# A change to a kernel

A Trainium2 kernel in raw Bass. Each change is traced through the code before it is run; then its result is given, and at the end why.

## The inputs

From the reference program:

~~~python
kernel_name = 'mk_metaformer_d2_conv_nhwc256_r4_8f92ba'
~~~

The reference program's inputs, by name, type and shape:

~~~text
x: float32 [4, 16, 16, 64]
L0_conv_Wq: float32 [64, 64]
L0_conv_Wk: float32 [64, 64]
L0_conv_Wv: float32 [64, 64]
L0_conv_w_lr: float32 [64]
L0_conv_w_forget: float32 [64]
L0_conv_w_eta: float32 [64]
L0_conv_w1_0: float32 [64, 128]
L0_conv_w2_0: float32 [128, 64]
L0_conv_w1_1: float32 [64, 128]
L0_conv_w2_1: float32 [128, 64]
L0_ffn_Wr: float32 [64, 8]
L0_ffn_br: float32 [8]
L0_ffn_ln_g: float32 [8, 64]
L0_ffn_ln_b: float32 [8, 64]
L0_ffn_W1: float32 [8, 64, 256]
L0_ffn_b1: float32 [8, 256]
L0_ffn_W2: float32 [8, 256, 64]
L0_ffn_b2: float32 [8, 64]
L1_conv_w1: float32 [1, 1, 64, 16]
L1_conv_b1: float32 [1, 1, 1, 16]
L1_conv_w2: float32 [3, 3, 64, 16]
L1_conv_b2: float32 [1, 1, 1, 16]
L1_conv_w3: float32 [1, 1, 64, 1]
L1_conv_b3: float32 [1, 1, 1, 1]
L1_ffn_U_i: float32 [64, 64]
L1_ffn_V_i: float32 [64, 64]
L1_ffn_b_i: float32 [64]
L1_ffn_U_f: float32 [64, 64]
L1_ffn_V_f: float32 [64, 64]
L1_ffn_b_f: float32 [64]
L1_ffn_U_c: float32 [64, 64]
L1_ffn_V_c: float32 [64, 64]
L1_ffn_b_c: float32 [64]
L1_ffn_U_o: float32 [64, 64]
L1_ffn_V_o: float32 [64, 64]
L1_ffn_b_o: float32 [64]
~~~

## The kernel

This version passes the check below. Parts that the changes do not touch are left out, as marked.

~~~python
from contextlib import ExitStack
import concourse.bass as bass
from concourse import mybir
import numpy as np
F32 = mybir.dt.float32
ALU = mybir.AluOpType
ACT = mybir.ActivationFunctionType
AX = mybir.AxisListType.X
B, T, C, D = 4, 16, 16, 64
DE = 128
NTOK = B * T * C
NT = NTOK // 128
E, H, HC = 8, 256, 2
W = 16
S = W * W
PADW = W + 2
KAPPA = 0.044715
RT2PI = float(np.sqrt(2.0 / np.pi))
CH = 16
TB = B * C
FILL, FILL_N = 3, 512
# ... lines 22 to 27 stand in the diff
def mid(ap, n):
    return bass.AP(ap.tensor, ap.offset, [ap.ap[0], [0, n], *ap.ap[1:]])
def build(nc, i_, out):
    with ExitStack() as ctx:
        def sb(name, shape):
            return ctx.enter_context(nc.sbuf_tensor(name, shape, F32))
        names = {}
        def sem(name):
            if name not in names:
                names[name] = ctx.enter_context(nc.semaphore(name))
            return names[name]
        bk = ctx.enter_context(nc.psum_tensor("bk", [128, 8, 512], F32))
        consts = sb("consts", [128, 268])
        ident = consts[:, 0:128]
        mj = consts[:, 128:192].rearrange("p (a c) -> p a c", a=2)
        mg = consts[:, 192:256]
        mb = consts[:, 256:260]
        ml = consts[:, 260:268]
# ... lines 46 to 77 left out
        qkv2 = sb("qkv2", [128, NT, 2])
        xnT = sb("xnT", [128, NTOK])
        gS = sb("gS", [3, NTOK])
        gsum = sb("gsum", [3, B * T])
        glin = sb("glin", [3, B * T])
        gat = sb("gat", [128, 3, T * B])
        alpha2 = sb("alpha2", [128, T * B])
# ... lines 85 to 92 stand in the diff
        QV = sb("QV", [128, NT, 2 * D])
        qq = sb("qq", [128, NTOK])
        big = sb("big", [128, E * HC * NTOK // 2])
        kblk = big[:, 0:1024]
        vneg = big[:, 1024:2048]
        gram = big[:, 2048:3072].rearrange("p (t c) -> p t c", t=T)
        ktokP = big[:, 3072:5120].rearrange("p (n b d) -> p n b d", n=NT, b=B)
        mem = sb("mem", [128, 5 * B * 2 * DE])
        def part(base, n, k):
            return mem[:, base:base + n * k].rearrange("p (n k) -> p n k", n=n)
        WB = B * 2 * DE
# ... lines 104 to 122 stand in the diff
        g0F = KK[:, :, :].rearrange("p n c -> p (n c)")
        g1F = QV[:, :, :].rearrange("p n c -> p (n c)")
        h1F = qksq[:, :, :].rearrange("p n c -> p (n c)")
        XT = KK
        x2A = sb("x2A", [128, NTOK])
        t1T = sb("t1T", [128, NTOK])
        L = sb("L", [128, NT, E])
# ... lines 130 to 141 left out
        hT = big[:, :].rearrange("p (e c n) -> p e c n", e=E, c=HC)
# ... lines 143 to 165 left out
        cs = bk[0:D, 4, 0:6 * B].rearrange("p (n b k) -> p n b k", n=2, b=B)
        warm = sb("warm", [1, 2])
        idle = ctx.enter_context(nc.sbuf_tensor("idle", [128, 128 + FILL_N], mybir.dt.bfloat16))
# ... lines 169 to 190 left out
        def _(pool):
            nc.gpsimd.memset(idle[:, :], 0.0)
            nc.gpsimd.memset(xnT[:, :], 0.0).then_inc(sem("idle"), 1)
            nc.gpsimd.memset(pads[:, :, :], 0.0)
# ... lines 195 to 199 left out
            def k_rows(n):
                nc.gpsimd.tensor_tensor(ktokP[:, n, :, :], mid(KK[:, n, 0:D], B), wide(mb, D), ALU.mult).then_inc(sem("ktok"), 1)
            by_row = "p w (a c) -> p w a c"
# ... lines 203 to 208 left out
            nc.gpsimd.tensor_tensor(Q[:, 2:4, :].rearrange(by_row, a=2), Ps[0][:, 2:4, :].rearrange(by_row, a=2),
                                    mid(wide(alpha1[:, 0, :], 128), 2), ALU.mult).then_inc(sem("Q1"), 1)
            nc.gpsimd.tensor_tensor(Q[:, 0:2, :].rearrange(by_row, a=B), Ps[0][:, 0:2, :].rearrange(by_row, a=B),
                                    mid(wide(alpha2[:, 0:B], D), 2), ALU.mult).then_inc(sem("Q2"), 1)
            for n in range(1, NT):
                k_rows(n)
            for t in range(1, T):
                old, new = Ps[(t - 1) % 2], Ps[t % 2]
# ... lines 217 to 222 stand in the diff
                                        mid(wide(alpha1[:, t, :], 128), 2), ALU.mult).then_inc(sem("S1"), 1)
# ... lines 224 to 236 stand in the diff
            pool.wait_ge(sem("ld_w1"), 48)
            nc.gpsimd.tensor_tensor(w1g[0:D, :, :], w1[0:D, :, :], wide(lng[:, :], H), ALU.mult).then_inc(sem("w1g"), 1)
            pool.wait_ge(sem("f_y"), 2)
            pool.wait_ge(sem("w1g"), 1)
            nc.gpsimd.memset(W3, 0.0).then_inc(sem("zeros3"), 1)
# ... lines 242 to 250 stand in the diff
            pe.wait_ge(sem("ln"), 1)
            for n in range(NT):
                ins = nc.tensor.transpose(bk[0:D, n // 4, (n % 4) * 128:(n % 4 + 1) * 128], xn[:, n, :], ident)
                if n % 4 == 3:
                    ins.then_inc(sem("xnT_ps"), 1)
            pe.wait_ge(sem("ld_a"), 48)
            pe.wait_ge(sem("xnT"), 2)
# ... lines 258 to 268 left out
            for n in range(NT):
                ins = nc.tensor.transpose(bk[:, n // 4, (n % 4) * 128:(n % 4 + 1) * 128], KK[:, n, :], ident)
# ... lines 271 to 274 left out
            for g in range(3):
                ins = nc.tensor.matmul(bk[:, 2, g * B * T:(g + 1) * B * T], gsel[:, g, :], glin[:, :], start=True, stop=True)
            ins.then_inc(sem("gate_ps"), 1)
            pe.wait_ge(sem("QV"), 1)
            for n in range(NT):
                ins = nc.tensor.transpose(bk[:, 4 + n // 4, (n % 4) * 128:(n % 4 + 1) * 128], QV[:, n, :], ident)
                if n % 4 == 3:
# ... lines 282 to 328 stand in the diff
                    for k in range(1, T):
                        n = (k - 1) // 2
                        ins = nc.tensor.matmul(bk[:, 6 - k // 8, (k % 8) * TB:(k % 8 + 1) * TB], kblk[:, n * 128:(n + 1) * 128],
                                               kblk[:, k * TB:(k + 1) * TB], start=True, stop=True)
                        if k % 8 == 7:
                            ins.then_inc(sem("gram_ps"), 1)
                pe.wait_ge(sem("h1T"), t + 1)
# ... lines 336 to 407 stand in the diff
            grad_w10(T - 1)
            busy(AFTER[0], 0)
            pe.wait_ge(sem("qq"), 2)
            pe.wait_ge(sem("FW"), 1)
            for n in range(2):
                nc.tensor.matmul(bk[:, 2 + n, :], FS[:, L1A, :], qq[:, n * 512:(n + 1) * 512], start=True,
# ... lines 414 to 418 left out
            for n in range(2):
                pe.wait_ge(sem("f_h1"), n + 1)
                nc.tensor.matmul(bk[:, 6 + n, :], FS[:, L1B, :], h1F[:, n * 512:(n + 1) * 512], start=True,
# ... lines 422 to 443 left out
            busy(AFTER[1], 7)
            pe.wait_ge(sem("XT"), 1)
            for n in range(NT):
                ins = nc.tensor.transpose(bk[:, 2 + n // 4, (n % 4) * 128:(n % 4 + 1) * 128], XT[:, n, :], ident)
# ... lines 448 to 469 left out
            def down_proj(g):
                hf, e = g // E, g % E
                if e == 0:
                    nc.tensor.matmul(bk[0:D, 2 + hf, :], b2[:, :], W8T[:, hf * 512:(hf + 1) * 512], start=True, stop=False,
                                     skip_group_check=True)
                pe.wait_ge(sem("hw"), g + 1)
                for c in range(HC):
                    ins = nc.tensor.matmul(bk[c * D:(c + 1) * D, 2 + hf, :], w2[:, e, c, :], hT[:, e, c, :],
                                           start=(e == 0 and c == 1), stop=(e == E - 1), skip_group_check=True)
# ... lines 479 to 489 left out
            for n in range(NT):
                ins = nc.tensor.transpose(bk[0:E, n // 4, (n % 4) * 128:(n % 4 + 1) * 128], W8[:, n, :], ident)
# ... lines 492 to 508 left out
            busy(AFTER[5], 0)
            pe.wait_ge(sem("ln"), 2)
            for n in range(NT):
                ins = nc.tensor.transpose(bk[0:D, 4 + n // 4, (n % 4) * 128:(n % 4 + 1) * 128], xn[:, n, :], ident)
# ... lines 513 to 520 left out
            def taps(bank, kind, src, first, last):
                for k in range(9):
                    ins = nc.tensor.matmul(bk[:, bank, 0:S], cw[:, kind, k, :], src[:, k // 3:k // 3 + W, k % 3:k % 3 + W],
                                           start=(first and k == 0), stop=(last and k == 8), skip_group_check=True)
                return ins
            busy(AFTER[6], 0)
# ... lines 527 to 537 left out
            for g in range(2):
                pe.wait_ge(sem("rz"), g + 1)
                for c in range(2):
                    ins = nc.tensor.transpose(bk[:, 2 + g, c * 128:(c + 1) * 128], rz[g][:, c * 128:(c + 1) * 128], ident)
                ins.then_inc(sem("A3_ps"), 1)
            busy(AFTER[7], 0)
            pe.wait_ge(sem("ln"), 3)
            for n in range(NT):
                ins = nc.tensor.transpose(bk[0:D, 4 + n // 4, (n % 4) * 128:(n % 4 + 1) * 128], xn[:, n, :], ident)
# ... lines 547 to 551 left out
            def inputs_part(chunk, g):
                k, row = gate_at[g]
                nc.tensor.matmul(bk[row:row + D, 2 * (chunk % 2) + k, 0:CH * B], lu[:, g, :], t3T[:, chunk * CH:(chunk + 1) * CH, :],
                                 start=True, stop=False, skip_group_check=True)
            def recurrent(s, g):
                k, row = gate_at[g]
                c = s % CH * B
                return nc.tensor.matmul(bk[row:row + D, 2 * (s // CH % 2) + k, c:c + B], lvh[:, g, :], hist[:, s, :],
                                        start=False, stop=True, skip_group_check=True)
# ... lines 561 to 563 left out
            for s in range(S):
# ... lines 565 to 572 left out
                for _ in range(fills if s + 1 < S else 0):
                    nc.tensor.matmul(bk[0:D, 5, 0:FILL_N], idle[:, 0:D], idle[:, 128:128 + FILL_N], start=True, stop=True)
            pe.wait_ge(sem("h_new"), S + 1)
            for n in range(NT):
                b, c = n // 2, n % 2
                ins = nc.tensor.transpose(bk[:, 7, n * D:(n + 1) * D], hist[0:D, 1 + c * 128:1 + (c + 1) * 128, b], ident[0:D, 0:D])
            ins.then_inc(sem("hs_ps"), 1)
        @block.scalar
        def _(act):
# ... lines 582 to 589 left out
            for n in range(2):
                act.wait_ge(sem("xnT_ps"), n + 1)
                nc.scalar.copy(xnT[0:D, n * 512:(n + 1) * 512], bk[0:D, n, :]).then_inc(sem("xnT"), 1)
# ... lines 593 to 597 left out
            table(ACT.Gelu_apprx_tanh)
            for n in range(2):
                act.wait_ge(sem("glog"), n + 1)
                nc.scalar.activation(gS[:, n * 512:(n + 1) * 512], bk[0:3, 2 + n, :], ACT.Tanh, scale=0.5).then_inc(sem("gS"), 1)
            for n in range(2):
                act.wait_ge(sem("v_ps"), n + 1)
                nc.scalar.mul(vneg[:, n * 512:(n + 1) * 512], bk[:, 6 + n, :], -1.0).then_inc(sem("vneg"), 1)
            for n in range(2):
                act.wait_ge(sem("qqT_ps"), n + 1)
                nc.scalar.copy(qq[:, :].rearrange("p (b t c) -> p t b c", b=B, t=T)[:, 8 * n:8 * n + 8, :, :],
# ... lines 608 to 642 stand in the diff
                        act.wait_ge(sem("p11"), t)
                    act.wait_ge(sem("Q1"), t + 1)
                    for p in range(2):
                        c = slice(p * 128, (p + 1) * 128)
                        ins = nc.scalar.activation(R[:, 2:4, c], Ps[par][:, 2:4, c], ACT.Copy, scale=beta1[:, t + 1, p:p + 1])
                    ins.then_inc(sem("R1"), 1)
            for n in range(2):
                act.wait_ge(sem("f_a0"), n + 1)
                nc.scalar.activation(g0F[:, n * 512:(n + 1) * 512], bk[:, 2 + n, :], ACT.Gelu_apprx_tanh, scale=1.0 / B).then_inc(sem("f_g0"), 1)
            for n in range(2):
                act.wait_ge(sem("f_a1"), n + 1)
                nc.scalar.activation(g1F[:, n * 512:(n + 1) * 512], bk[:, 6 + n, :], ACT.Gelu_apprx_tanh, scale=1.0 / B).then_inc(sem("f_g1"), 1)
            table(ACT.Sqrt)
            for k, dst in enumerate((c1a, c1b, c1a)):
                act.wait_ge(sem("c1_ps"), k + 1)
                nc.scalar.copy(dst[:, :], bk[0:D + 1, 2 + k % 2, 0:D + 1]).then_inc(sem("c1"), 1)
                if k == 0:
                    act.wait_ge(sem("w1row_ps"), 1)
                    act.wait_ge(sem("w1g"), 1)
                    nc.scalar.copy(w1g[D:D + 1, :, :].rearrange("p (k n) h -> p k (n h)", k=4), bk[64:65, 4:8, :]).then_inc(sem("w1row"), 1)
# ... lines 663 to 665 left out
            for n in range(2):
                act.wait_ge(sem("XT_ps"), n + 1)
                nc.scalar.copy(x2A[0:D, n * 512:(n + 1) * 512], bk[0:D, 2 + n, :]).then_inc(sem("x2A"), 1)
# ... lines 669 to 675 left out
            nc.scalar.activation(p1[:, :], md[:, :], ACT.Tanh, scale=0.5).then_inc(sem("p12"), 1)
# ... lines 677 to 679 left out
            for n in range(2):
                nc.scalar.copy(W8T[:, n * 512:(n + 1) * 512], bk[0:E, n, :]).then_inc(sem("W8T"), 1)
# ... lines 682 to 685 left out
            for n in range(2):
                act.wait_ge(sem("xcT_ps"), n + 1)
                nc.scalar.copy(xcT[0:D, n * 512:(n + 1) * 512], bk[0:D, 4 + n, :]).then_inc(sem("xcT"), 1)
# ... lines 689 to 699 left out
            for s in range(S):
                cols = slice(s % CH * B, (s % CH + 1) * B)
                bank = 2 * (s // CH % 2)
                act.wait_ge(sem("gates_ig"), s + 1)
                nc.scalar.activation(gp[:, :, 0:2], wide(bk[0:D, bank, cols], 2), ACT.Tanh)
                nc.scalar.activation(bk[0:D, 6, 1:3 * B:3], bk[D:2 * D, bank, cols], ACT.Tanh, scale=0.5).then_inc(sem("in_gate"), 1)
                act.wait_ge(sem("gate_o"), s + 1)
                nc.scalar.activation(og[:, :], bk[0:D, bank + 1, cols], ACT.Tanh, scale=0.5)
                act.wait_ge(sem("c_new"), s + 1)
                nc.scalar.activation(bk[0:D, 6, 16:16 + B], cs[:, s % 2, :, 2], ACT.Tanh, scale=0.5).then_inc(sem("tanh_c"), 1)
        @block.vector
        def _(dve):
            links, norms = [0], [0]
            def link(ins):
                links[0] += 1
                ins.then_inc(sem("dve"), 1)
                dve.wait_ge(sem("dve"), links[0])
            def own_step(ins):
                links[0] += 1
                ins.then_inc(sem("dve"), 1)
                return links[0]
            def newton(y, v, tmp):
                link(nc.vector.tensor_tensor(tmp, y, y, ALU.mult))
                link(nc.vector.scalar_tensor_tensor(tmp, tmp, -0.5, v, ALU.mult, ALU.mult))
                link(nc.vector.scalar_tensor_tensor(y, tmp, 1.5, y, ALU.add, ALU.mult))
            def rstd():
                norms[0] += 1
                dve.wait_ge(sem("std"), norms[0])
                link(nc.vector.reciprocal(sd[:, :], sd[:, :]))
                newton(sd[:, :], rs[:, :], nt[:, 0:NT])
            def norm(src, dst, eps, signal):
                for n in range(NT):
                    ins = nc.vector.bn_stats(bst[:, n, :], src[:, n, :])
                link(ins)
                for n in range(NT):
                    ins = nc.vector.bn_aggr(mv[:, n, :], bst[:, n, :])
                link(ins)
                nc.vector.tensor_scalar(rs[:, :], mv[:, :, 1], eps, None, ALU.add).then_inc(sem("var"), 1)
                nc.vector.tensor_tensor(xc[:, :, :], src, wide(mv[:, :, 0], D), ALU.subtract)
                rstd()
                ins = nc.vector.tensor_tensor(dst, xc[:, :, :], wide(sd[:, :], D), ALU.mult)
# ... lines 741 to 746 left out
            link(nc.vector.tensor_reduce(qkr[:, :, :], qksq[:, :, :].rearrange("p n (a c) -> p n a c", a=2), AX, ALU.add))
            nc.vector.tensor_scalar(qkv2[:, :, :], qkr[:, :, :], 1e-24, None, ALU.max).then_inc(sem("qk_sq"), 1)
            dve.wait_ge(sem("qk_n"), 1)
            link(nc.vector.reciprocal(qkr[:, :, :], qkr[:, :, :]))
            newton(qkr[:, :, :], qkv2[:, :, :], nt[:, :].rearrange("p (n a) -> p n a", a=2))
            qk = bk[:, 4:6, :].rearrange("p k (n c) -> p k n c", n=4)
            def unit(dst, a):
                return nc.vector.tensor_tensor(dst.rearrange("p (k n) c -> p k n c", n=4), qk[:, :, :, a * D:(a + 1) * D],
                                               wide(qkr[:, :, a].rearrange("p (k n) -> p k n", n=4), D), ALU.mult)
# ... lines 756 to 760 left out
            for n in range(2):
                dve.wait_ge(sem("kkT_ps"), n + 1)
                nc.vector.tensor_tensor(kblk[:, n * 512:(n + 1) * 512].rearrange("p (t a c) -> p t a c", t=8, a=2),
                                        bk[:, n, :].rearrange("p (t a c) -> p t a c", t=8, a=2), mid(mj, 8),
                                        ALU.mult).then_inc(sem("kblk"), 1)
            dve.wait_ge(sem("ld_g"), 32)
            dve.wait_ge(sem("gS"), 2)
            link(nc.vector.tensor_reduce(gsum[:, :], gS[:, :].rearrange("p (s c) -> p s c", c=C), AX, ALU.add))
            nc.vector.tensor_scalar(glin[:, :], gsum[:, :], gaff[:, 0:1], gaff[:, 1:2], ALU.mult, ALU.add).then_inc(sem("glin"), 1)
            dve.wait_ge(sem("gate_ps"), 1)
# ... lines 771 to 784 stand in the diff
            def new_weights(t, w, signal):
                return nc.vector.tensor_tensor(Ps[t % 2][:, w, :], Q[:, w, :], bk[:, from_bank[w], lo[w]:lo[w] + 256],
# ... lines 787 to 808 stand in the diff
                        nc.vector.tensor_tensor(gram[:, 8 * n + first:8 * n + 8, :],
                                                bk[:, 6 - n, first * TB:].rearrange("p (t c) -> p t c", c=TB), mid(mg, 8 - first),
# ... lines 811 to 849 stand in the diff
            dve.wait_ge(sem("dw21"), T)
            new_weights(T, L2B, "p21")
            dve.wait_ge(sem("Q1"), T)
            dve.wait_ge(sem("dw11"), T)
            new_weights(T, L1B, "p11")
            dve.wait_ge(sem("dw10"), T)
            new_weights(T, L1A, "p10")
            dve.wait_ge(sem("p10"), T)
            PT = Ps[T % 2]
            link(nc.vector.tensor_tensor(FS[:, :, :], PT[:, :, 0:128], PT[:, :, 128:256], ALU.add))
            nc.vector.tensor_tensor(FW20[:, :, :], mid(FS[:, L2A, 0:D], 2), mid(FS[:, L2A, D:2 * D], 2), ALU.add)
            link(nc.vector.tensor_tensor(FW21[:, :], FS[:, L2B, 0:D], FS[:, L2B, D:2 * D], ALU.add))
# ... lines 862 to 865 left out
            nc.vector.tensor_scalar(sc0[:, :, 1:D], mid(w3[:, 0:D - 1], NT), 1.0, None, ALU.add)
# ... lines 867 to 871 left out
            for n in range(2):
# ... lines 873 to 875 left out
                link(ins)
            link(norm(xs[:, :, :], XT[:, :, D:2 * D], 1e-5, None))
            link(nc.vector.tensor_tensor(st[:, :], sd[:, :], sd[:, :], ALU.mult))
            link(nc.vector.tensor_tensor(rs[:, :], mv[:, :, 1], st[:, :], ALU.mult))
            nc.vector.tensor_scalar(rs[:, :], rs[:, :], 1e-5, None, ALU.add).then_inc(sem("var"), 1)
            rstd()
            nc.vector.tensor_tensor(XT[:, :, 0:D], XT[:, :, D:2 * D], wide(sd[:, :], D), ALU.mult).then_inc(sem("XT"), 1)
# ... lines 883 to 886 left out
            link(nc.vector.tensor_tensor(L[:, :, :], bk[:, 0, 0:NT * E].rearrange("p (n e) -> p n e", n=NT), mid(br[:, :], NT), ALU.add))
            def first_max(src, m, pick):
                link(nc.vector.tensor_reduce(m[:, :], src[:, :, :], AX, ALU.max))
                link(nc.vector.tensor_tensor(eq[:, :, :], src[:, :, :], wide(m[:, :], E), ALU.is_equal))
                flat = "p n e -> p (n e)"
                link(nc.vector.tensor_tensor_scan(cum[:, :, :].rearrange(flat), notfirst[:, :], eq[:, :, :].rearrange(flat),
                                                  0.0, ALU.mult, ALU.add))
                link(nc.vector.scalar_tensor_tensor(pick[:, :, :], cum[:, :, :], 1.0, eq[:, :, :], ALU.is_equal, ALU.mult))
            first_max(L, m1, pick1)
            link(nc.vector.scalar_tensor_tensor(L2[:, :, :], pick1[:, :, :], -3.0e38, L[:, :, :], ALU.mult, ALU.add))
            first_max(L2, m2, pick2)
            nc.vector.tensor_tensor(md[:, :], m1[:, :], m2[:, :], ALU.subtract).then_inc(sem("md"), 1)
            dve.wait_ge(sem("p12"), 1)
            nc.vector.tensor_scalar(p2[:, :], p1[:, :], -0.5, 0.5, ALU.mult, ALU.add)
            link(nc.vector.tensor_scalar(p1[:, :], p1[:, :], 0.5, 0.5, ALU.mult, ALU.add))
            link(nc.vector.tensor_tensor(pick1[:, :, :], pick1[:, :, :], wide(p1[:, :], E), ALU.mult))
            link(nc.vector.tensor_tensor(pick2[:, :, :], pick2[:, :, :], wide(p2[:, :], E), ALU.mult))
            nc.vector.tensor_tensor(W8[:, :, :], pick1[:, :, :], pick2[:, :, :], ALU.add).then_inc(sem("W8"), 1)
            nc.vector.tensor_tensor(fold[:, :], ident[:, 0:D], ident[:, D:2 * D], ALU.add)
            link(nc.vector.tensor_tensor(pick3[:, :], ident[:, 0:E], ident[:, 32:32 + E], ALU.add))
            link(nc.vector.tensor_tensor(pick3[:, :], pick3[:, :], ident[:, 64:64 + E], ALU.add))
            nc.vector.tensor_copy(sel.rearrange("p (e m) -> p e m", e=E), wide(pick3[:, :], 128)).then_inc(sem("sel"), 1)
# ... lines 909 to 915 left out
            def split(n):
                cols = slice(n * 512, (n + 1) * 512)
                dve.wait_ge(sem("W8T"), n + 1)
                link(nc.vector.tensor_copy(W3[0:E, cols], W8T[:, cols]))
                link(nc.vector.tensor_tensor(rest[32:32 + E, cols], W8T[:, cols], W3[0:E, cols], ALU.subtract))
                link(nc.vector.tensor_copy(W3[32:32 + E, cols], rest[32:32 + E, cols]))
                nc.vector.tensor_tensor(W3[64:64 + E, cols], rest[32:32 + E, cols], W3[32:32 + E, cols],
                                        ALU.subtract).then_inc(sem("W3"), 1)
            split(0)
            def add_back(hf):
                dve.wait_ge(sem("back"), hf + 1)
                link(nc.vector.tensor_tensor(xs[:, 4 * hf:4 * hf + 4, :], xs[:, 4 * hf:4 * hf + 4, :],
                                             bk[:, 2 + hf, 0:4 * D].rearrange("p (n d) -> p n d", n=4), ALU.add))
            for g in range(2 * E):
                dve.wait_ge(sem("hT"), (g + 1) * HC)
                dve.wait_ge(sem("spread"), g + 1)
                nc.vector.tensor_tensor(hT[:, g % E, :, :], hT[:, g % E, :, :], mid(bk[:, g % 2, :], HC), ALU.mult).then_inc(sem("hw"), 1)
# ... lines 933 to 944 left out
            for k, (need, bank) in enumerate(((1, 0), (2, 0), (3, 1))):
                dve.wait_ge(sem("z_ps"), need)
                nc.vector.tensor_scalar(inner(zim[bank]), bk[:, bank, 0:S].rearrange("p (y x) -> p y x", x=W), cb2[:, 0:1], None,
                                        ALU.add).then_inc(sem("z"), 1)
            for g in range(2):
# ... lines 950 to 953 left out
                link(ins)
            link(nc.vector.tensor_tensor(prod[:, :, 1:D + 1], A3[:, :, :], mid(w3[:, :], NT), ALU.mult))
            link(nc.vector.tensor_reduce(st[:, :], prod[:, :, 1:D + 1], AX, ALU.add))
            link(nc.vector.tensor_scalar(prod[:, :, 0:1], wide(st[:, :], 1), -1.0, b3n[:, 0:1], ALU.mult, ALU.add))
# ... lines 958 to 989 left out
def layouts(a):
# ... lines 991 to 995 left out
    half = np.arange(128) // 64
# ... lines 997 to 1005 left out
    lr = -0.1 * 2.0 / (C * D)
# ... lines 1007 to 1030 left out
    for q in range(B):
        lo, hi = w2[0:32], w2[32:64]
# ... lines 1033 to 1062 left out
~~~

## The check

Each version is built for the chip and then run in the instruction-level simulator with its race detector on. The run must end, and the outputs must be finite and agree with the reference within bounds. A version can fail by a data race, a semaphore race, a deadlock, NaN or inf, wrong values, a read of memory that it has not written, or a refusal by the build. The simulator fills memory that was never written with NaN and refuses most reads of bytes that still belong to an earlier tile.

## Change 1, to the kernel above

~~~diff
--- before.py
+++ after.py
@@ -22,6 +22,7 @@
 LEAD = 6
 AFTER = (8, 14, 10, 4, 0, 20, 4, 28)
 L2B, L1B, L2A, L1A = range(4)
+GAPS = (0, 0, 0, 0, 0, 0, 0)
 SQ = float(np.sqrt(3.0 * RT2PI * KAPPA))
 def wide(ap, n):
     return bass.AP(ap.tensor, ap.offset, [*ap.ap, [0, n]])
@@ -85,8 +86,9 @@
         beta2 = sb("beta2", [128, T * B])
         alpha1 = sb("alpha1", [128, T, 2])
         beta1 = sb("beta1", [128, T, 2])
-        lrsel = sb("lrsel", [128, NT, 2 * B])
-        lrtok = sb("lrtok", [128, NT])
+        lrsel = sb("lrsel", [128, T, B])
+        lrtok = sb("lrtok", [128, T])
+        own1 = sb("own1", [128, T])
         qksq = sb("qksq", [128, NT, 2 * D])
         qkr = sb("qkr", [128, NT, 2])
         KK = sb("KK", [128, NT, 2 * D])
@@ -104,19 +106,19 @@
         Ps = [part(0, 4, 256), part(WB, 4, 256)]
         Q = part(2 * WB, 4, 256)
         R = part(3 * WB, 4, 256)
-        pads = big[:, 5120:7680].rearrange("p (n c) -> p n c", c=128)
-        g0T = [pads[:, n, :] for n in range(2)]
-        g1T = [pads[:, 2 + n, :] for n in range(2)]
-        da1T = [pads[:, 4 + n, :] for n in range(2)]
-        r0P = [pads[:, 6 + n, :] for n in range(2)]
-        h1P = [pads[:, 8 + 2 * n:10 + 2 * n, :] for n in range(2)]
-        dP = [pads[:, 12 + 2 * n:14 + 2 * n, :] for n in range(2)]
-        dh1P = [pads[:, 16 + 2 * n:18 + 2 * n, :] for n in range(2)]
-        q0, u0, t0, q1, u1, t1, r1 = (sb(f"gp_{c}", [128, TB]) for c in ("q0", "u0", "t0", "q1", "u1", "t1", "r1"))
-        w0, z0, w1_, z1 = (bk[:, 7, n * TB:(n + 1) * TB] for n in range(4))
+        pads = big[:, 5120:7936].rearrange("p (n c) -> p n c", c=128)
+        gT = [pads[:, n, :] for n in range(2)]
+        daT = [pads[:, 2 + n, :] for n in range(2)]
+        hdP = [pads[:, 4 + 2 * n:6 + 2 * n, :] for n in range(2)]
+        dh1P = [pads[:, 8 + 2 * n:10 + 2 * n, :] for n in range(2)]
+        h1tokP = [pads[:, 12 + 2 * n:14 + 2 * n, :] for n in range(2)]
+        dtokP = [pads[:, 16 + 2 * n:18 + 2 * n, :] for n in range(2)]
+        da0tok = [pads[:, 20 + n, :] for n in range(2)]
+        q0, u0, t0, q1, u1, t1, z1 = (sb(f"gp_{c}", [128, TB]) for c in ("q0", "u0", "t0", "q1", "u1", "t1", "z1"))
+        w0, z0, w1_, y1 = (bk[:, 7, n * TB:(n + 1) * TB] for n in range(4))
         W21T, W20T, W11T = (sb(c, [128, 2, 128]) for c in ("W21T", "W20T", "W11T"))
-        g0tok, g1tok, da1tok, da0tok, r0tok = (sb(c, [128, 128]) for c in ("g0tok", "g1tok", "da1tok", "da0tok", "r0tok"))
-        h1tokP, dtokP, dh1tokP = (sb(c, [128, 2, 128]) for c in ("h1tokP", "dtokP", "dh1tokP"))
+        gtok, datok = (sb(c, [128, 128]) for c in ("gtok", "datok"))
+        dh1tokP = sb("dh1tokP", [128, 2, 128])
         FS = sb("FS", [128, 4, 128])
         FW20 = sb("FW20", [128, 2, D])
         FW21 = sb("FW21", [128, D])
@@ -217,6 +219,13 @@
                 pool.wait_ge(sem("Q2"), t)
                 nc.gpsimd.tensor_tensor(R[:, 0:2, :].rearrange(by_row, a=B), old[:, 0:2, :].rearrange(by_row, a=B),
                                         mid(wide(beta2[:, t * B:(t + 1) * B], D), 2), ALU.mult).then_inc(sem("R2"), 1)
+                pool.wait_ge(sem("p20"), t)
+                pool.wait_ge(sem("p21"), t)
+                nc.gpsimd.tensor_tensor(Q[:, 0:2, :].rearrange(by_row, a=B), new[:, 0:2, :].rearrange(by_row, a=B),
+                                        mid(wide(alpha2[:, t * B:(t + 1) * B], D), 2), ALU.mult).then_inc(sem("S2"), 1)
+                pool.wait_ge(sem("S2"), t)
+                pool.wait_ge(sem("R2"), t)
+                nc.gpsimd.tensor_tensor(Q[:, 0:2, :], Q[:, 0:2, :], R[:, 0:2, :], ALU.subtract).then_inc(sem("Q2"), 1)
                 pool.wait_ge(sem("p10"), t)
                 pool.wait_ge(sem("p11"), t)
                 nc.gpsimd.tensor_tensor(Q[:, 2:4, :].rearrange(by_row, a=2), new[:, 2:4, :].rearrange(by_row, a=2),
@@ -224,13 +233,6 @@
                 pool.wait_ge(sem("S1"), t)
                 pool.wait_ge(sem("R1"), t)
                 nc.gpsimd.tensor_tensor(Q[:, 2:4, :], Q[:, 2:4, :], R[:, 2:4, :], ALU.subtract).then_inc(sem("Q1"), 1)
-                pool.wait_ge(sem("p20"), t)
-                pool.wait_ge(sem("p21"), t)
-                nc.gpsimd.tensor_tensor(Q[:, 0:2, :].rearrange(by_row, a=B), new[:, 0:2, :].rearrange(by_row, a=B),
-                                        mid(wide(alpha2[:, t * B:(t + 1) * B], D), 2), ALU.mult).then_inc(sem("S2"), 1)
-                pool.wait_ge(sem("S2"), t)
-                pool.wait_ge(sem("R2"), t)
-                nc.gpsimd.tensor_tensor(Q[:, 0:2, :], Q[:, 0:2, :], R[:, 0:2, :], ALU.subtract).then_inc(sem("Q2"), 1)
             nc.gpsimd.memset(w1g[:, :, :], 0.0)
             nc.gpsimd.memset(x2A[:, :], 0.0).then_inc(sem("zeros"), 1)
             pool.wait_ge(sem("zeros"), 1)
@@ -242,9 +244,9 @@
             nc.gpsimd.memset(hist[:, :, :], 0.0).then_inc(sem("h_zeros"), 1)
         @block.tensor
         def _(pe):
-            def busy(count, bank):
+            def busy(count, bank, n=512):
                 for _ in range(count):
-                    nc.tensor.matmul(bk[:, bank, 0:512], idle[:, 0:128], idle[:, 128:128 + 512], start=True, stop=True)
+                    nc.tensor.matmul(bk[:, bank, 0:n], idle[:, 0:128], idle[:, 128:128 + n], start=True, stop=True)
             pe.wait_ge(sem("idle"), 1)
             busy(AFTER[2], 7)
             pe.wait_ge(sem("ld_id"), 16)
@@ -282,47 +284,45 @@
                     ins.then_inc(sem("qqT_ps"), 1)
             def grad_w11(t):
                 pe.wait_ge(sem("h1tok"), t + 1)
-                pe.wait_ge(sem("da1tok"), t + 1)
-                pe.wait_ge(sem("dtok"), t + 1)
-                for p in range(2):
-                    ins = nc.tensor.matmul(bk[:, 5, p * 128:(p + 1) * 128], h1tokP[:, p, :], da1tok[:, :], start=True, stop=True)
+                pe.wait_ge(sem("datok"), t + 1)
+                for p in range(2):
+                    ins = nc.tensor.matmul(bk[:, 5, p * 128:(p + 1) * 128], h1tokP[t % 2][:, p, :], datok[:, :], start=True, stop=True)
                 ins.then_inc(sem("dw11"), 1)
             def grad_w10(t):
                 pe.wait_ge(sem("ktok"), t // 2 + 1)
                 for p in range(2):
                     ins = nc.tensor.matmul(bk[:, 6, p * 128:(p + 1) * 128],
-                                           ktokP[:, t // 2, 2 * p:2 * p + 2, :].rearrange("p j d -> p (j d)"), da0tok[:, :],
+                                           ktokP[:, t // 2, 2 * p:2 * p + 2, :].rearrange("p j d -> p (j d)"), da0tok[t % 2],
                                            start=True, stop=True)
                 ins.then_inc(sem("dw10"), 1)
             pe.wait_ge(sem("kblk"), 2)
             pe.wait_ge(sem("ld_m"), 16)
             for t in range(T):
                 par = t % 2
-                cs = par * TB
+                cs, co = par * TB, (1 - par) * TB
                 Pt = Ps[par]
                 pr = [slice(p * 128, (p + 1) * 128) for p in range(2)]
                 pc = [slice(32 * p, 32 * p + 32) for p in range(2)]
                 tc = [slice(cs + 32 * p, cs + 32 * p + 32) for p in range(2)]
+                oc = [slice(co + 32 * p, co + 32 * p + 32) for p in range(2)]
                 if t == 0:
                     for p in range(2):
                         ins = nc.tensor.matmul(bk[:, 0, pc[p]], Pt[:, L1A, pr[p]], kblk[:, 32 * p:32 * p + 32], start=True, stop=True)
+                    ins.then_inc(sem("a0"), 1)
+                    nc.tensor.matmul(bk[:, 1, 0:TB], ident, kblk[:, 0:TB], start=True, stop=False, skip_group_check=True)
                 else:
                     pe.wait_ge(sem("da0"), t)
-                    ins = nc.tensor.matmul(bk[:, 0, 0:TB], da0tok[:, :], gram[:, t, :], start=False, stop=True, skip_group_check=True)
-                ins.then_inc(sem("a0"), 1)
-                nc.tensor.matmul(bk[:, 1, 0:TB], ident, kblk[:, t * TB:(t + 1) * TB], start=True, stop=False, skip_group_check=True)
-                if t:
+                    nc.tensor.matmul(bk[:, 0, 0:TB], da0tok[1 - par], gram[:, t, :], start=False, stop=True,
+                                     skip_group_check=True).then_inc(sem("a0"), 1)
                     grad_w11(t - 1)
                 pe.wait_ge(sem("g0"), t + 1)
                 if t:
+                    pe.wait_ge(sem("k_seed"), t)
                     pe.wait_ge(sem("p20"), t)
                 for p in range(2):
-                    ins = nc.tensor.matmul(bk[:, 1, pc[p]], Pt[:, L2A, pr[p]], g0T[par][:, tc[p]], start=False, stop=False,
+                    ins = nc.tensor.matmul(bk[:, 1, pc[p]], Pt[:, L2A, pr[p]], gT[par][:, tc[p]], start=False, stop=False,
                                            skip_group_check=True)
                 ins.then_inc(sem("h1_ps"), 1)
-                for p in range(2):
-                    ins = nc.tensor.transpose(bk[:, 3, pr[p]], Pt[:, L2A, pr[p]], ident)
-                ins.then_inc(sem("w20T_ps"), 1)
                 if t:
                     grad_w10(t - 1)
                 else:
@@ -336,72 +336,63 @@
                 if t:
                     pe.wait_ge(sem("p11"), t)
                 for p in range(2):
-                    ins = nc.tensor.matmul(bk[:, 2, pc[p]], Pt[:, L1B, pr[p]], h1P[par][:, p, tc[p]], start=True, stop=True)
+                    ins = nc.tensor.matmul(bk[:, 2, pc[p]], Pt[:, L1B, pr[p]], hdP[par][:, p, tc[p]], start=True, stop=True)
                 ins.then_inc(sem("a1"), 1)
-                if t == 0:
-                    pe.wait_ge(sem("vneg"), 2)
-                nc.tensor.matmul(bk[:, 1, 0:TB], ident, vneg[:, t * TB:(t + 1) * TB], start=False, stop=False, skip_group_check=True)
                 if t:
                     pe.wait_ge(sem("p21"), t)
                 for p in range(2):
-                    nc.tensor.transpose(bk[:, 4, pr[p]], Pt[:, L2B, pr[p]], ident)
-                nc.tensor.transpose(bk[:, 4, 256:384], g0T[par], ident).then_inc(sem("g0tok_ps"), 1)
+                    ins = nc.tensor.transpose(bk[:, 4, pr[p]], Pt[:, L2B, pr[p]], ident)
+                ins.then_inc(sem("w21T_ps"), 1)
                 pe.wait_ge(sem("g1"), t + 1)
-                for p in range(2):
-                    ins = nc.tensor.matmul(bk[:, 1, pc[p]], Pt[:, L2B, pr[p]], g1T[par][:, tc[p]], start=False, stop=False,
+                pe.wait_ge(sem("v_sub"), t + 1)
+                for p in range(2):
+                    ins = nc.tensor.matmul(bk[:, 1, pc[p]], Pt[:, L2B, pr[p]], gT[par][:, oc[p]], start=False, stop=False,
                                            skip_group_check=True)
                 ins.then_inc(sem("pred_ps"), 1)
-                pe.wait_ge(sem("w20T"), t + 1)
                 for p in range(2):
                     nc.tensor.transpose(bk[:, 3, pr[p]], Pt[:, L1B, pr[p]], ident)
-                nc.tensor.transpose(bk[:, 3, 256:384], g1T[par], ident).then_inc(sem("g1tok_ps"), 1)
+                nc.tensor.transpose(bk[:, 3, 256:384], gT[par], ident).then_inc(sem("gtok_ps"), 1)
                 pe.wait_ge(sem("dT"), t + 1)
                 pe.wait_ge(sem("w21T"), t + 1)
                 for p in range(2):
-                    ins = nc.tensor.matmul(bk[:, 0, TB + 32 * p:TB + 32 * p + 32], W21T[:, p, :], dP[par][:, p, tc[p]], start=True,
-                                           stop=True)
+                    ins = nc.tensor.matmul(bk[:, 4, pc[p]], W21T[:, p, :], hdP[par][:, p, oc[p]], start=True, stop=True)
                 ins.then_inc(sem("dg1_ps"), 1)
                 for p in range(2):
-                    nc.tensor.transpose(bk[:, 5, pr[p]], h1P[par][:, p, :], ident)
-                for p in range(2):
-                    ins = nc.tensor.transpose(bk[:, 5, 256 + p * 128:256 + (p + 1) * 128], dP[par][:, p, :], ident)
-                ins.then_inc(sem("dtok_ps"), 1)
+                    ins = nc.tensor.transpose(bk[:, 5, pr[p]], hdP[par][:, p, :], ident)
+                ins.then_inc(sem("hdtok_ps"), 1)
+                for p in range(2):
+                    ins = nc.tensor.transpose(bk[:, 6, 256 + p * 128:256 + (p + 1) * 128], Pt[:, L2A, pr[p]], ident)
+                ins.then_inc(sem("w20T_ps"), 1)
                 pe.wait_ge(sem("da1T"), t + 1)
                 pe.wait_ge(sem("w11T"), t + 1)
                 for p in range(2):
-                    ins = nc.tensor.matmul(bk[:, 1, pc[p]], W11T[:, p, :], da1T[par][:, tc[p]], start=False, stop=True,
+                    ins = nc.tensor.matmul(bk[:, 1, pc[p]], W11T[:, p, :], daT[par][:, tc[p]], start=False, stop=(t == T - 1),
                                            skip_group_check=True)
                 ins.then_inc(sem("dh1_ps"), 1)
-                pe.wait_ge(sem("g0tok"), t + 1)
-                nc.tensor.transpose(bk[:, 4, 0:128], da1T[par], ident)
                 pe.wait_ge(sem("r0"), t + 1)
-                nc.tensor.transpose(bk[:, 4, 128:256], r0P[par], ident).then_inc(sem("r0tok_ps"), 1)
+                nc.tensor.transpose(bk[:, 0, 128:256], daT[par], ident).then_inc(sem("datok_ps"), 1)
+                pe.wait_ge(sem("gtok"), t + 1)
+                pe.wait_ge(sem("dtok"), t + 1)
+                nc.tensor.matmul(bk[:, 4, 256:512], gtok[:, :], dtokP[par].rearrange("p a c -> p (a c)"), start=True,
+                                 stop=True).then_inc(sem("dw21"), 1)
+                pe.wait_ge(sem("dh1T"), t + 1)
+                for p in range(2):
+                    ins = nc.tensor.transpose(bk[:, 3, pr[p]], dh1P[par][:, p, :], ident)
+                ins.then_inc(sem("dh1tok_ps"), 1)
+                pe.wait_ge(sem("w20T"), t + 1)
+                for p in range(2):
+                    ins = nc.tensor.matmul(bk[:, 2, 0:128], dh1P[par][:, p, :], W20T[:, p, :], start=(p == 0), stop=(p == 1))
+                ins.then_inc(sem("dg0_ps"), 1)
+                pe.wait_ge(sem("dh1tok"), t + 1)
+                nc.tensor.matmul(bk[:, 6, 0:256], gtok[:, :], dh1tokP[:, :, :].rearrange("p a c -> p (a c)"), start=True,
+                                 stop=True).then_inc(sem("dw20"), 1)
                 if t + 1 < T:
+                    pe.wait_ge(sem("datok"), t + 1)
                     pe.wait_ge(sem("Q1"), t + 1)
                     for p in range(2):
                         c = (t + 1) * TB + 32 * p
                         nc.tensor.matmul(bk[:, 0, pc[p]], Q[:, L1A, pr[p]], kblk[:, c:c + 32], start=(p == 0), stop=False,
                                          skip_group_check=True)
-                pe.wait_ge(sem("dh1T"), t + 1)
-                pe.wait_ge(sem("g1tok"), t + 1)
-                for p in range(2):
-                    ins = nc.tensor.transpose(bk[:, 3, pr[p]], dh1P[par][:, p, :], ident)
-                ins.then_inc(sem("dh1tok_ps"), 1)
-                for p in range(2):
-                    ins = nc.tensor.matmul(bk[:, 2, 0:128], dh1P[par][:, p, :], W20T[:, p, :], start=(p == 0), stop=(p == 1))
-                ins.then_inc(sem("dg0_ps"), 1)
-                if t:
-                    pe.wait_ge(sem("p10"), t)
-                else:
-                    pe.wait_ge(sem("gram"), 2)
-                pe.wait_ge(sem("dh1tok"), t + 1)
-                nc.tensor.matmul(bk[:, 6, 0:256], g0tok[:, :], dh1tokP[:, :, :].rearrange("p a c -> p (a c)"), start=True,
-                                 stop=True).then_inc(sem("dw20"), 1)
-                pe.wait_ge(sem("dtok"), t + 1)
-                pe.wait_ge(sem("da1tok"), t + 1)
-                pe.wait_ge(sem("r0tok"), t + 1)
-                nc.tensor.matmul(bk[:, 4, 256:512], g1tok[:, :], dtokP[:, :, :].rearrange("p a c -> p (a c)"), start=True,
-                                 stop=True).then_inc(sem("dw21"), 1)
             grad_w11(T - 1)
             pe.wait_ge(sem("da0"), T)
             pe.wait_ge(sem("p20"), T)
@@ -608,35 +599,33 @@
                                bk[:, 4 + n, :].rearrange("p (t b c) -> p t b c", t=8, b=B)).then_inc(sem("qq"), 1)
             for t in range(T):
                 par = t % 2
-                own = slice(par * TB, (par + 1) * TB)
-                lr = lrtok[:, t // 2:t // 2 + 1]
+                own, other = slice(par * TB, (par + 1) * TB), slice((1 - par) * TB, (2 - par) * TB)
+                lr = lrtok[:, t:t + 1]
                 act.wait_ge(sem("a0"), t + 1)
-                nc.scalar.activation(g0T[par][:, own], bk[:, 0, 0:TB], ACT.Gelu_apprx_tanh).then_inc(sem("g0"), 1)
+                nc.scalar.activation(gT[par][:, own], bk[:, 0, 0:TB], ACT.Gelu_apprx_tanh).then_inc(sem("g0"), 1)
                 nc.scalar.activation(q0[:, :], bk[:, 0, 0:TB], ACT.Square, scale=SQ).then_inc(sem("q0"), 1)
-                act.wait_ge(sem("w20T_ps"), t + 1)
-                nc.scalar.mul(W20T[:, :, :].rearrange("p a c -> p (a c)"), bk[:, 3, 0:256], 0.5).then_inc(sem("w20T"), 1)
                 act.wait_ge(sem("a1"), t + 1)
-                nc.scalar.activation(g1T[par][:, own], bk[:, 2, 0:TB], ACT.Gelu_apprx_tanh).then_inc(sem("g1"), 1)
+                nc.scalar.activation(gT[par][:, other], bk[:, 2, 0:TB], ACT.Gelu_apprx_tanh).then_inc(sem("g1"), 1)
                 nc.scalar.activation(q1[:, :], bk[:, 2, 0:TB], ACT.Square, scale=SQ).then_inc(sem("q1"), 1)
-                act.wait_ge(sem("g0tok_ps"), t + 1)
-                nc.scalar.mul(W21T[:, :, :].rearrange("p a c -> p (a c)"), bk[:, 4, 0:256], 0.5).then_inc(sem("w21T"), 1)
+                act.wait_ge(sem("w21T_ps"), t + 1)
+                nc.scalar.mul(W21T[:, :, :].rearrange("p a c -> p (a c)"), bk[:, 4, 0:256], -0.5).then_inc(sem("w21T"), 1)
                 act.wait_ge(sem("u1"), t + 1)
                 nc.scalar.activation(t1[:, :], u1[:, :], ACT.Tanh, scale=1.0 / 3.0).then_inc(sem("t1"), 1)
-                act.wait_ge(sem("g1tok_ps"), t + 1)
-                nc.scalar.copy(W11T[:, :, :].rearrange("p a c -> p (a c)"), bk[:, 3, 0:256]).then_inc(sem("w11T"), 1)
                 act.wait_ge(sem("u0"), t + 1)
                 nc.scalar.activation(t0[:, :], u0[:, :], ACT.Tanh, scale=1.0 / 3.0).then_inc(sem("t0"), 1)
+                act.wait_ge(sem("gtok_ps"), t + 1)
+                nc.scalar.copy(W11T[:, :, :].rearrange("p a c -> p (a c)"), bk[:, 3, 0:256]).then_inc(sem("w11T"), 1)
                 if t == 0:
                     act.wait_ge(sem("lr"), 1)
-                nc.scalar.activation(g0tok[:, :], bk[:, 4, 256:384], ACT.Copy, scale=lr).then_inc(sem("g0tok"), 1)
-                nc.scalar.activation(g1tok[:, :], bk[:, 3, 256:384], ACT.Copy, scale=lr).then_inc(sem("g1tok"), 1)
-                act.wait_ge(sem("dtok_ps"), t + 1)
-                nc.scalar.activation(h1tokP[:, :, :].rearrange("p a c -> p (a c)"), bk[:, 5, 0:256], ACT.Copy,
-                                     scale=lr).then_inc(sem("h1tok"), 1)
-                act.wait_ge(sem("r0tok_ps"), t + 1)
-                nc.scalar.activation(r0tok[:, :], bk[:, 4, 128:256], ACT.Copy, scale=lr).then_inc(sem("r0tok"), 1)
-                nc.scalar.copy(dtokP[:, :, :].rearrange("p a c -> p (a c)"), bk[:, 5, 256:512]).then_inc(sem("dtok"), 1)
-                nc.scalar.copy(da1tok[:, :], bk[:, 4, 0:128]).then_inc(sem("da1tok"), 1)
+                nc.scalar.activation(gtok[:, :], bk[:, 3, 256:384], ACT.Copy, scale=lr).then_inc(sem("gtok"), 1)
+                act.wait_ge(sem("hdtok_ps"), t + 1)
+                nc.scalar.copy(dtokP[par][other, :, :].rearrange("p a c -> p (a c)"), bk[other, 5, 0:256]).then_inc(sem("dtok"), 1)
+                act.wait_ge(sem("w20T_ps"), t + 1)
+                nc.scalar.mul(W20T[:, :, :].rearrange("p a c -> p (a c)"), bk[:, 6, 256:512], 0.5).then_inc(sem("w20T"), 1)
+                act.wait_ge(sem("datok_ps"), t + 1)
+                nc.scalar.activation(datok[:, :], bk[:, 0, 128:256], ACT.Copy, scale=own1[:, t:t + 1]).then_inc(sem("datok"), 1)
+                nc.scalar.activation(h1tokP[par][own, :, :].rearrange("p a c -> p (a c)"), bk[own, 5, 0:256], ACT.Copy,
+                                     scale=lrtok[own, t:t + 1]).then_inc(sem("h1tok"), 1)
                 if t + 1 < T:
                     if t:
                         act.wait_ge(sem("p10"), t)
@@ -771,14 +760,18 @@
             link(nc.vector.tensor_copy(gat[:, :, :], bk[:, 2, 0:3 * B * T].rearrange("p (g s) -> p g s", g=3)))
             nc.vector.tensor_tensor(alpha2[:, B:], gat[:, 0, B:], gat[:, 1, B:], ALU.add)
             nc.vector.tensor_copy(alpha2[:, 0:B], gat[:, 1, 0:B])
-            nc.vector.tensor_tensor(lrsel[:, :, :], gat[:, 2, :].rearrange("p (n a) -> p n a", n=NT), mid(ml, NT), ALU.mult)
+            nc.vector.tensor_tensor(lrsel[:, :, :], gat[:, 2, :].rearrange("p (t b) -> p t b", t=T), mid(mb, T), ALU.mult)
             link(nc.vector.tensor_tensor(beta2[:, B:], gat[:, 0, B:], gat[:, 1, 0:T * B - B], ALU.mult))
             for j in range(2):
                 r = slice(64 * j, 64 * j + 64)
                 nc.vector.tensor_copy(alpha1[r, :, :], alpha2[r, :].rearrange("p (t a j) -> p t a j", a=2, j=2)[:, :, :, j])
                 ins = nc.vector.tensor_copy(beta1[r, 1:, :], beta2[r, B:].rearrange("p (t a j) -> p t a j", a=2, j=2)[:, :, :, j])
             ins.then_inc(sem("rates"), 1)
-            nc.vector.tensor_reduce(lrtok[:, :], lrsel[:, :, :], AX, ALU.add).then_inc(sem("lr"), 1)
+            link(nc.vector.tensor_reduce(lrtok[:, :], lrsel[:, :, :], AX, ALU.add))
+            link(nc.vector.tensor_copy(own1[:, :], lrtok[:, :]))
+            for j in range(2):
+                ins = nc.vector.memset(own1[64 * j:64 * j + 64, j::2], 1.0)
+            ins.then_inc(sem("lr"), 1)
             def masked(dst, src):
                 return nc.vector.tensor_tensor(dst, src.rearrange("p (a c) -> p a c", a=2), mj, ALU.mult)
             from_bank, lo = (4, 5, 6, 6), (256, 0, 0, 0)
@@ -787,22 +780,28 @@
                                                ALU.add).then_inc(sem(signal), 1)
             for t in range(T):
                 par = t % 2
-                own = slice(par * TB, (par + 1) * TB)
-                def paired(tile):
-                    return bass.AP(tile.tensor, tile.offset + par * TB, [tile.ap[0], [128 + 32, 2], [1, 32]])
+                own, other = slice(par * TB, (par + 1) * TB), slice((1 - par) * TB, (2 - par) * TB)
+                def paired(tile, half):
+                    return bass.AP(tile.tensor, tile.offset + half * TB, [tile.ap[0], [128 + 32, 2], [1, 32]])
                 if t:
                     dve.wait_ge(sem("Q2"), t)
+                    dve.wait_ge(sem("dw21"), t)
+                    new_weights(t, L2B, "p21")
                     dve.wait_ge(sem("dw20"), t)
                     new_weights(t, L2A, "p20")
                     dve.wait_ge(sem("Q1"), t)
                     dve.wait_ge(sem("dw11"), t)
                     new_weights(t, L1B, "p11")
                 dve.wait_ge(sem("h1_ps"), t + 1)
-                masked(paired(h1P[par]), bk[:, 1, 0:TB]).then_inc(sem("h1T"), 1)
+                masked(paired(hdP[par], par), bk[:, 1, 0:TB]).then_inc(sem("h1T"), 1)
                 if t:
-                    dve.wait_ge(sem("dw21"), t)
-                    new_weights(t, L2B, "p21")
+                    dve.wait_ge(sem("dw10"), t)
+                    new_weights(t, L1A, "p10")
                 else:
+                    dve.wait_ge(sem("vneg"), 2)
+                dve.wait_ge(sem("h1T"), t + 1)
+                nc.vector.tensor_tensor(bk[:, 1, 0:TB], vneg[:, t * TB:(t + 1) * TB], bk[:, 1, 0:TB], ALU.add).then_inc(sem("v_sub"), 1)
+                if t == 0:
                     for n in range(2):
                         first = 1 - n
                         dve.wait_ge(sem("gram_ps"), n + 1)
@@ -811,39 +810,36 @@
                                                 ALU.mult).then_inc(sem("gram"), 1)
                 dve.wait_ge(sem("q0"), t + 1)
                 nc.vector.scalar_tensor_tensor(u0[:, :], q0[:, :], 3.0 * RT2PI, bk[:, 0, 0:TB], ALU.add, ALU.mult).then_inc(sem("u0"), 1)
-                w_at0 = own_step(nc.vector.scalar_tensor_tensor(w0, q0[:, :], 1.0 * RT2PI, bk[:, 0, 0:TB], ALU.add, ALU.mult))
-                if t:
-                    dve.wait_ge(sem("dw10"), t)
-                    new_weights(t, L1A, "p10")
                 dve.wait_ge(sem("q1"), t + 1)
                 nc.vector.scalar_tensor_tensor(u1[:, :], q1[:, :], 3.0 * RT2PI, bk[:, 2, 0:TB], ALU.add, ALU.mult).then_inc(sem("u1"), 1)
                 dve.wait_ge(sem("pred_ps"), t + 1)
-                masked(paired(dP[par]), bk[:, 1, 0:TB]).then_inc(sem("dT"), 1)
+                masked(paired(hdP[par], 1 - par), bk[:, 1, 0:TB]).then_inc(sem("dT"), 1)
                 w_at1 = own_step(nc.vector.scalar_tensor_tensor(w1_, q1[:, :], 1.0 * RT2PI, bk[:, 2, 0:TB], ALU.add, ALU.mult))
+                w_at0 = own_step(nc.vector.scalar_tensor_tensor(w0, q0[:, :], 1.0 * RT2PI, bk[:, 0, 0:TB], ALU.add, ALU.mult))
                 dve.wait_ge(sem("t1"), t + 1)
                 dve.wait_ge(sem("dve"), w_at1)
-                z_at1 = own_step(nc.vector.scalar_tensor_tensor(z1, t1[:, :], -1.0, w1_, ALU.add, ALU.mult))
-                dve.wait_ge(sem("dve"), z_at1)
-                n_at1 = own_step(nc.vector.scalar_tensor_tensor(w1_, t1[:, :], 1.0, z1, ALU.add, ALU.mult))
-                dve.wait_ge(sem("dve"), n_at1)
-                nc.vector.scalar_tensor_tensor(r1[:, :], t1[:, :], 1.0, w1_, ALU.add, ALU.subtract).then_inc(sem("r1"), 1)
-                dve.wait_ge(sem("r1"), t + 1)
-                dve.wait_ge(sem("dg1_ps"), t + 1)
-                nc.vector.tensor_tensor(da1T[par][:, own], bk[:, 0, TB:2 * TB], r1[:, :], ALU.mult).then_inc(sem("da1T"), 1)
+                z_at1 = own_step(nc.vector.scalar_tensor_tensor(z1[:, :], t1[:, :], -1.0, w1_, ALU.add, ALU.mult))
                 dve.wait_ge(sem("t0"), t + 1)
                 dve.wait_ge(sem("dve"), w_at0)
                 z_at0 = own_step(nc.vector.scalar_tensor_tensor(z0, t0[:, :], -1.0, w0, ALU.add, ALU.mult))
-                dve.wait_ge(sem("dve"), z_at0)
+                dve.wait_ge(sem("dg1_ps"), t + 1)
+                dve.wait_ge(sem("dve"), z_at1)
+                y_at1 = own_step(nc.vector.scalar_tensor_tensor(y1, z1[:, :], -1.0, bk[:, 4, 0:TB], ALU.add, ALU.mult))
+                dve.wait_ge(sem("dve"), y_at1)
+                nc.vector.scalar_tensor_tensor(daT[par][:, own], t1[:, :], 1.0, y1, ALU.add, ALU.mult).then_inc(sem("da1T"), 1)
                 n_at0 = own_step(nc.vector.scalar_tensor_tensor(w0, t0[:, :], 1.0, z0, ALU.add, ALU.mult))
                 dve.wait_ge(sem("dve"), n_at0)
-                nc.vector.scalar_tensor_tensor(r0P[par][:, own], t0[:, :], 1.0, w0, ALU.add, ALU.subtract).then_inc(sem("r0"), 1)
+                nc.vector.scalar_tensor_tensor(daT[par][:, other], t0[:, :], 1.0, w0, ALU.add, ALU.subtract).then_inc(sem("r0"), 1)
                 dve.wait_ge(sem("dh1_ps"), t + 1)
-                masked(paired(dh1P[par]), bk[:, 1, 0:TB]).then_inc(sem("dh1T"), 1)
+                masked(paired(dh1P[par], par), bk[:, 1, 0:TB]).then_inc(sem("dh1T"), 1)
+                if t + 1 < T:
+                    dve.wait_ge(sem("dh1T"), t + 1)
+                    nc.vector.tensor_copy(bk[:, 1, 0:TB], kblk[:, (t + 1) * TB:(t + 2) * TB]).then_inc(sem("k_seed"), 1)
                 dve.wait_ge(sem("dh1tok_ps"), t + 1)
                 nc.vector.tensor_copy(dh1tokP[:, :, :].rearrange("p a c -> p (a c)"), bk[:, 3, 0:256]).then_inc(sem("dh1tok"), 1)
                 dve.wait_ge(sem("dg0_ps"), t + 1)
-                dve.wait_ge(sem("r0tok"), t + 1)
-                nc.vector.tensor_tensor(da0tok[:, :], bk[:, 2, 0:128], r0tok[:, :], ALU.mult).then_inc(sem("da0"), 1)
+                dve.wait_ge(sem("datok"), t + 1)
+                nc.vector.tensor_tensor(da0tok[par][own, :], bk[own, 2, 0:128], datok[other, :], ALU.mult).then_inc(sem("da0"), 1)
             dve.wait_ge(sem("Q2"), T)
             dve.wait_ge(sem("dw20"), T)
             new_weights(T, L2A, "p20")
~~~

### Trace

1. Hunks in order.
- `GAPS` is added and not read in any printed line.
- `lrsel` becomes [128,T,B], `lrtok` becomes [128,T], and `own1` [128,T] is new.
- `pads` grows from 20 to 22 blocks. It now holds `gT`, `daT`, `hdP`, `dh1P`, `h1tokP`, `dtokP`, `da0tok`. `z1` moves to SBUF and `y1` takes its place in bank 7.
- Pool does the Q2 update before the Q1 update.
- `busy` gains `n=512`.
- PE: dg1 moves to bank 4, w20T to bank 6 [256:512], datok to bank 0 [128:256]. Bank 1 is seeded by DVE. Several waits are dropped.
- ACT: merged token copies, scaled by `lrtok` or `own1`.
- DVE: builds `own1`, adds `v_sub` and `k_seed`, uses the y1 formula, and reorders new_weights.

2. Space. `pads` ends at 7936 and `big` has 8·2·1024/2 = 8192 columns; 22·128 = 2816 matches. Separate token tiles shrink by more than `own1` and the others add. Whether an omitted line also uses `big[:, 7680:7936]` during the loop is not printed.

3. Learning rates. Partitions are (half, b, c). `lrsel = gat[:,2,(t b)] * mid(mb,T)`, reduced over b, gives `lrtok[p,t]` = the rate of p's batch at t. This relies on `mb` marking the batch in both halves, as `k_rows` uses it on 128-token rows. `own1` is a copy, then 1.0 in half j at columns j::2: at t=0 rows 0:64 are 1, at t=1 rows 64:128. The copy follows a `link`, and ACT waits `lr` after the second memset.

4. Do the merged halves mix? At t=1, own=64:128, other=0:64.
- `gT[1]` holds g0 in own and g1 in other; `gtok` is its transpose times lr.
- `dtokP[1]` is written only in rows other, so dw21 sees only g1·d.
- `dh1P[1]` is nonzero only in own columns, so dw20 sees only g0·dh1.
- `h1tokP[1]` is written only in own, with lr. `datok` own rows carry factor 1, so dw11 carries one lr; its r0 rows meet zeros.
- `da0tok[1][own] = bk[own,2] * datok[other]` is dg0·r0·lr, token for token; its other half stays zero for gram and dw10.
The unwritten rows rely on `memset(pads, 0.0)`, whose slice now covers all 22 blocks. The lines ordering that memset before the first writers are partly omitted; the first writer is still ACT's g0.

5. Sign of da1. z1=(t1−1)w1, y1=(z1−1)·dg1, da1=(t1+1)·y1 = −[(t1+1)−(t1+1)z1]·dg1. The bracket is the old r1, and W21T is now scaled by −0.5. The signs cancel.

6. Bank 1 without `start`. At t=0, `ident·kblk` with start=True sets the bits for columns 0:64. L2A adds; DVE reads h1; `v_sub` rewrites the columns after `wait_ge(h1T, t+1)`; PE waits `v_sub` before L2B. After dh1, `k_seed` waits dh1T and writes k for t+1, and PE waits `k_seed` ≥ t. Do the adds survive a DVE write? The Trainium skill's PSUM page says VectorE writes neither set nor clear the bits, and a matmul without first_mm adds where they are set. A nonzero seed would be lost only if some first_mm cleared bank 1. The printed loop's other start=True matmuls and transposes go to banks 0, 2, 3, 4, 5 and 6. So at t=1, 7 and 15 the bits are still set and the seed counts.

7. Bank 0. The datok transpose clears the bank's bits, but L1A then starts with p=0 first_mm. p=1 overwrites its cleared columns, and gram adds to both. No dg1 goes to bank 0 any more. The transpose waits `r0`, which follows u0 and w0; L1A waits `datok`, so ACT's read is over.

8. Bank 6 lost its explicit `p10`/`gram` wait before dw20. At t=7: p20 reads dw20(6), then PE writes dw10(6), then p10 reads. In DVE order p10 precedes v_sub, dT, dh1T and dh1tok. PE writes w20T after `dT ≥ 8` and dw20 after `dh1tok ≥ 8`. At t=0 both gram reads also precede dT. The skill calls the VectorE queue strict FIFO, so a later DVE signal covers these PSUM reads. ACT's W20T read ends before dg0, hence before dw20.

9. Banks 4, 5, 3, 2.
- Bank 4: w21T transposes wait p21; dg1 waits w21T; dw21 waits r0, issued after the y1 read.
- Bank 5: hdtok follows p11; dw11 follows `h1tok`, the later of ACT's two reads.
- Bank 3: dh1tok transposes follow gtok; the next W11T transposes follow `dh1tok`.
- Bank 2: dg0 follows dh1T, past w1_; the next a1 follows `da0`.

10. DVE self-dependences. n_at0 reads z0 without its old wait on z_at0. Counts run w_at1=k, w_at0=k+1, z_at1=k+2, z_at0=k+3, y_at1=k+4. `wait_ge(dve, y_at1)` stands before n_at0, so z0 is covered. Waits on k, k+1 and k+2 with a later increment pending are each met by their own increment, as all increments come from one FIFO engine.

11. Operand rules. Each new DVE op has at most one PSUM tensor input: v_sub (vneg SBUF), y1 (z1 SBUF, bank 4), daT (t1 SBUF, y1 PSUM). da0 has inputs at different start partitions, but one is PSUM. The skill's hang and refusal clauses concern two SBUF inputs. PSUM outputs are fp32.

12. Deadlock. Take t=1.
- DVE needs Q2≥1, dw21≥1, dw20≥1 from tick 0, then dw11≥1, which PE issues after a0. PE waits k_seed 1 and p20 1 before h1_ps; DVE reaches both without it.
- p10 needs dw10, issued right after h1_ps; v_sub follows and releases pred.
- ACT t0 needs u0, which precedes pred in DVE. W11T precedes da1T's consumer; W20T needs w20T_ps, issued before dh1.
- Pool at t=1: S2, Q2=2, then p10/p11, R1≥1 (ACT tick 0), Q1=2, which PE awaits at tick end. ACT's R1 waits Q1≥2 after datok and h1tok.
- At t=15 k_seed and L1A are skipped; the tail needs Q1, Q2 = 16, which Pool's loop reaches.

13. Early p21 write. Ps[t%2] from t−2 is read by Pool's R2 in loop t−1; Q2 ≥ t covers it. R1's read is covered by Q1 ≥ t before p11.

14. Weighing. No fault follows from the printed lines. The riskiest access is the DVE seed of bank 1 under start=False matmuls, closed by the t=0 start=True matmul and `pe.wait_ge(sem("k_seed"), t)`. Next is dw20 without its p10 wait, closed by DVE order ahead of dh1tok. Remaining doubt lies in omitted uses of `big` and the pads ordering. The forecast is a pass.

Verdict before the run: it passes the check (chance of passing: 86 in 100).

### Result

The version failed with a data race.

~~~text
RaceCondition: Single-core race (core 0)
READ(mem) without proper synchronization with prior op WRITE(mem) which is Pool instruction #27, but this READ is only synchronized with Pool instructions through #18.
Prior Instruction I-111 :  PL TensorTensor wait:S[p21]>=1 out=[dt.float32@mem_set+2048:[[5120, 128], [1, 512]]] in=[dt.float32@mem_set+1024:[[5120, 128], [1, 512]], dt.float32@alpha2_set+4:[[64, 128], [0, 2], [1, 4], [0, 64]]] op=AluOpType.mult  update:S[S2]++1
Current Instruction I-6005 : DVE TensorTensor wait:S[dw11]>=1 out=[dt.float32@mem_set+1280:[[5120, 128], [1, 256]]] in=[dt.float32@mem_set+2304:[[5120, 128], [1, 256]], dt.float32@bk_set+2560:[[4096, 128], [1, 256]]] op=AluOpType.add  update:S[p11]++1
~~~

## Trying a fix

The read is DVE I-6005, p11 at t=1: its input mem_set+2304 is 2*WB+256, so Q row 1. L1B is 1, because L2B, L1B, L2A, L1A = range(4). The write is Pool I-111, S2 at t=1, over Q rows 0:2. The change moved that block ahead of the p10/p11 waits, leaving only p20 and p21, so S2 may overwrite row 1 before p11 reads it, and read new row 1 before p11 writes it. It needs p11. The swap also voids an inference: L2A is row 2, in the Q1 group, and p20 waits only Q2, which formerly came after Q1. A repair that keeps Pool's new order and the row layout must put Q1 before p20, in the loop and in the tail. Correcting the waits keeps Pool's new order and touches no row layout.

~~~diff
--- before.py
+++ after.py
@@ -220,5 +220,5 @@
                 nc.gpsimd.tensor_tensor(R[:, 0:2, :].rearrange(by_row, a=B), old[:, 0:2, :].rearrange(by_row, a=B),
                                         mid(wide(beta2[:, t * B:(t + 1) * B], D), 2), ALU.mult).then_inc(sem("R2"), 1)
-                pool.wait_ge(sem("p20"), t)
+                pool.wait_ge(sem("p11"), t)
                 pool.wait_ge(sem("p21"), t)
                 nc.gpsimd.tensor_tensor(Q[:, 0:2, :].rearrange(by_row, a=B), new[:, 0:2, :].rearrange(by_row, a=B),
@@ -788,7 +788,7 @@
                     dve.wait_ge(sem("dw21"), t)
                     new_weights(t, L2B, "p21")
+                    dve.wait_ge(sem("Q1"), t)
                     dve.wait_ge(sem("dw20"), t)
                     new_weights(t, L2A, "p20")
-                    dve.wait_ge(sem("Q1"), t)
                     dve.wait_ge(sem("dw11"), t)
                     new_weights(t, L1B, "p11")
@@ -842,4 +842,5 @@
                 nc.vector.tensor_tensor(da0tok[par][own, :], bk[own, 2, 0:128], datok[other, :], ALU.mult).then_inc(sem("da0"), 1)
             dve.wait_ge(sem("Q2"), T)
+            dve.wait_ge(sem("Q1"), T)
             dve.wait_ge(sem("dw20"), T)
             new_weights(T, L2A, "p20")
~~~

With p11 waited, S2 follows both the write of new row 1 and the read of Q row 1; Q1 now precedes every p20. No cycle appears: p11 at t needs only Q2 of t and dw11, while Q1 of t comes from Pool's loop t-1, which needs p10 of t-1 and R1. Both counts reach 16 for the tail. Counts and space stay unchanged. The remaining risk is a second fault in the merged halves or in left-out lines, so a pass is likely. Chance of passing: 84 in 100.

The patched version passed the check.

The message names the `p11` hazard alone; the missing `Q1` wait before `p20` is read from the printed code. The pass bears out the added waits together, though no hunk was tested alone, and the patched version was not run on a chip. It cures the fault. The `Q2` update gives up starting before `p11`, and `p20` starting before `Q1`. "p20 waits only Q2" omits `dw21` and `dw20`; "needs only Q2 of t and dw11" omits `Q1` and, ahead of `p11` in DVE's order, `dw21` and `dw20`. `alpha2` still scales L1B and `alpha1` L2A.

## Why change 1 failed

Separate engines are ordered only by semaphores, as the Trainium skill's architecture page states, so the waits that stand ahead of a block, its own or earlier ones, must cover every row that it shares with another engine. Before the change, Pool's wait on `p10` stood ahead of both blocks and covered all four rows.

A chip could give wrong values: Pool may use stale L1B weights, or the add may read an already rescaled row. Not run there.

The trace in hindsight. Step 1 recorded "Pool does the Q2 update before the Q1 update", but no step set Pool's pairs 0:2 and 2:4 against `L2B, L1B, L2A, L1A = range(4)`. Step 12 ran those waits for deadlock alone.

Step 13 is false for row 2. It says "R1's read is covered by Q1 ≥ t before p11", but R1 reads `Ps[par][:, 2:4, c]`, which includes L2A, and `p20` overwrites that row before the wait on `Q1`. The direct cover it claimed is missing; others remain, such as PE issuing `dw20` after `gtok`, which ACT signals after that R1 read. The patched version supplies the direct cover.

The missing `Q1` wait before `p20` bites from t=2: at t=1 the `Q1` signal stands ahead of the first `Q2` signal in Pool's code, so the wait on `Q2` covers it. Step 14's "No fault follows from the printed lines" is false: the row constants, Pool's slices and the waits that show both hazards are all printed.

Writing the row numbers beside Pool's waits on `p20` and `p21` would have shown row 1 unguarded.

To carry over. When blocks that update slices of one buffer are reordered, expand each slice through its index constants and check that the waits which now stand ahead of the block, its own or earlier ones, cover every row it shares with another engine. A wait in the block that used to run first may have been guarding the other block's rows.
